# A change to a kernel

A Trainium2 kernel in raw Bass. Each change is traced through the code before it is run; then its result is given, and at the end why.

## The inputs

From the reference program:

~~~python
kernel_name = 'mk_dlrm_tower_d1_rec_r8_a581c6'
~~~

The reference program's inputs, by name, type and shape:

~~~text
r_dense_features: float32 [2048, 128]
ids: int32 [2048, 26]
tbl_0: float32 [1250, 128]
tbl_1: float32 [125000, 128]
tbl_2: float32 [12500, 128]
tbl_3: float32 [1250, 128]
tbl_4: float32 [1000, 128]
tbl_5: float32 [1250, 128]
tbl_6: float32 [1250, 128]
tbl_7: float32 [12500, 128]
tbl_8: float32 [1250, 128]
tbl_9: float32 [1000, 128]
tbl_10: float32 [1250, 128]
tbl_11: float32 [1000, 128]
tbl_12: float32 [1000, 128]
tbl_13: float32 [12500, 128]
tbl_14: float32 [1000, 128]
tbl_15: float32 [1250, 128]
tbl_16: float32 [1250, 128]
tbl_17: float32 [12500, 128]
tbl_18: float32 [12500, 128]
tbl_19: float32 [1250, 128]
tbl_20: float32 [1000, 128]
tbl_21: float32 [1000, 128]
tbl_22: float32 [1250, 128]
tbl_23: float32 [12500, 128]
tbl_24: float32 [12500, 128]
tbl_25: float32 [1000, 128]
W_top1: float32 [607, 512]
b_top1: float32 [512]
W_top2: float32 [512, 256]
b_top2: float32 [256]
W_top3: float32 [256, 1]
~~~

## The kernel

This version passes the check below.

~~~python
from contextlib import ExitStack
import concourse.bass as bass
from concourse import mybir
BATCH, FIELDS, DIM = 2048, 26, 128
VECTORS = FIELDS + 1
PAIRS = VECTORS * (VECTORS - 1) // 2
DELTAS = VECTORS // 2
PAD = 32
TILE = 128
TILES = 2
CHUNK = TILES * TILE
CHUNKS = BATCH // CHUNK
QUADS = 4
GROUPS = TILE // QUADS
CHUNK_GROUPS = CHUNK // QUADS
FIELDS_PER_BANK = 4
BATCHES = -(-VECTORS // FIELDS_PER_BANK)
GROUPS_PER_BANK = 4
GROUPS_PER_STEP = 2 * GROUPS_PER_BANK
STEPS = GROUPS // GROUPS_PER_STEP
HIDDEN1, HIDDEN2 = 512, 256
PAIR_TILES = 3
PAIR_ROWS = PAIRS // PAIR_TILES
WHOLE = PAIR_ROWS // VECTORS
REST = PAIR_ROWS - WHOLE * VECTORS
KTILES = PAIR_TILES + 1
MTILES1, MTILES2 = HIDDEN1 // 128, HIDDEN2 // 128
WRAP = VECTORS + DELTAS
def batch_fields(b):
    return range(b * FIELDS_PER_BANK, min((b + 1) * FIELDS_PER_BANK, VECTORS))
def pair_runs():
    for k in range(PAIR_TILES):
        for w in range(WHOLE):
            yield k, w * VECTORS, k * WHOLE + w + 1, 0, VECTORS
        yield k, WHOLE * VECTORS, DELTAS, k * REST, REST
def build(nc, dense, ids, tables, w1, b1, w2, b2, w3, out):
    fp32, int32 = mybir.dt.float32, mybir.dt.int32
    ALU, ACT = mybir.AluOpType, mybir.ActivationFunctionType
    scratch = nc.dram_tensor("scratch", (128, WRAP, CHUNK_GROUPS), fp32, kind="Internal").ap()
    w1_pairs = w1[0:PAIRS, :].rearrange("(k p) n -> p k n", p=PAIR_ROWS)
    with ExitStack() as ctx:
        def sb(name, shape, dt=fp32):
            return ctx.enter_context(nc.sbuf_tensor(name, shape, dt))
        def ps(name, shape):
            return ctx.enter_context(nc.psum_tensor(name, shape, fp32))
        def sem(name):
            return ctx.enter_context(nc.semaphore(name))
        identity = sb("identity", [128, 128])
        index = [sb(f"index{t}", [TILE, FIELDS], int32) for t in range(TILES)]
        rows = [sb(f"rows{t}", [TILE, VECTORS, DIM]) for t in range(TILES)]
        vectors = [sb(f"vectors{t}", [DIM, TILE, PAD]) for t in range(TILES)]
        products = sb("products", [128, VECTORS, CHUNK_GROUPS])
        features = sb("features", [128, KTILES, CHUNK])
        w1_sb = sb("w1_sb", [128, KTILES, HIDDEN1])
        w1_again = sb("w1_again", [128, HIDDEN1])
        w2_sb = sb("w2_sb", [128, MTILES1, HIDDEN2])
        w3_sb = sb("w3_sb", [128, MTILES2])
        b1_sb = sb("b1_sb", [128, MTILES1])
        b2_sb = sb("b2_sb", [128, MTILES2])
        hidden1 = sb("hidden1", [128, MTILES1, CHUNK])
        hidden2 = sb("hidden2", [128, MTILES2, CHUNK])
        y_sb = sb("y_sb", [1, BATCH])
        transposed = ps("transposed", [128, 2, FIELDS_PER_BANK, TILE])
        gram = ps("gram", [128, 2, 2, 512])
        mlp = ps("mlp", [128, 2, 2, CHUNK])
        ids_loaded = [sem(f"ids_loaded{t}") for t in range(TILES)]
        dense_loaded = [sem(f"dense_loaded{t}") for t in range(TILES)]
        rows_loaded = [[sem(f"rows_loaded{t}_{b}") for b in range(BATCHES)] for t in range(TILES)]
        identity_made = sem("identity_made")
        pads_zeroed = sem("pads_zeroed")
        weights_loaded = sem("weights_loaded")
        weights_summed = sem("weights_summed")
        batch_transposed = sem("batch_transposed")
        batch_kept = sem("batch_kept")
        step_multiplied = sem("step_multiplied")
        step_kept = sem("step_kept")
        scratch_written = sem("scratch_written")
        pairs_loaded = sem("pairs_loaded")
        layer_multiplied = sem("layer_multiplied")
        layer_kept = sem("layer_kept")
        out_written = sem("out_written")
        TR = TILES * BATCHES
        GR = TILES * STEPS
        SCRATCH_DMAS = 2
        PAIR_DMAS = len(list(pair_runs()))
        WEIGHT_DMAS = 7
        LAYER = 4
        block = ctx.enter_context(nc.Block())
        @block.sync
        def _(sp):
            def load_tile(at, t):
                sp.dma_start(index[t][:, :], ids[bass.ds(at, TILE), :]).then_inc(ids_loaded[t], 16)
                sp.dma_start(rows[t][:, 0, :], dense[bass.ds(at, TILE), :]).then_inc(dense_loaded[t], 16)
            def reorder(chunk):
                sp.wait_ge(step_kept, chunk * GR + (2 + GR))
                sp.dma_start(scratch[:, 0:VECTORS, :], products[:, :, :]).then_inc(scratch_written, 16)
                sp.dma_start(scratch[:, VECTORS:WRAP, :], products[:, 0:WRAP - VECTORS, :])\
                    .then_inc(scratch_written, 16)
                sp.wait_ge(scratch_written, 16 * SCRATCH_DMAS + chunk * (16 * SCRATCH_DMAS))
                for k, row, delta, i, count in pair_runs():
                    pairs = bass.AP(scratch.tensor, i * WRAP * CHUNK_GROUPS + (i + delta) * CHUNK_GROUPS,
                                    [[(WRAP + 1) * CHUNK_GROUPS, count],
                                     [PAD * WRAP * CHUNK_GROUPS, QUADS], [1, CHUNK_GROUPS]])
                    into = features[row:row + count, k, :].rearrange("p (q g) -> p q g", q=QUADS)
                    sp.dma_start(into, pairs).then_inc(pairs_loaded, 16)
            for t in range(TILES):
                load_tile(t * TILE, t)
            with sp.Fori(0, CHUNKS - 1) as c:
                for t in range(TILES):
                    at = sp.snap(c * CHUNK + (CHUNK + t * TILE))
                    sp.wait_ge(batch_transposed, c * TR + (t + 1) * BATCHES)
                    load_tile(at, t)
                reorder(c)
            reorder(CHUNKS - 1)
            sp.wait_ge(layer_kept, LAYER * CHUNKS)
            sp.dma_start(out.rearrange("b o -> o b"), y_sb[:, :]).then_inc(out_written, 16)
            sp.wait_ge(out_written, 16)
        @block.gpsimd
        def _(pool):
            nc.gpsimd.memset(identity[:, :], 0.0).then_inc(identity_made, 1)
            pool.wait_ge(identity_made, 1)
            nc.gpsimd.affine_select(out=identity[:, :], in_=identity[:, :], compare_op=ALU.not_equal, fill=1.0,
                                    base=0, pattern=[[-1, 128]], channel_multiplier=1).then_inc(identity_made, 1)
            def gather(t, b):
                for v in batch_fields(b):
                    if v:
                        pool.indirect_dma_start(
                            rows[t][:, v, :], None, tables[v - 1][:, :],
                            bass.IndirectOffsetOnAxis(ap=index[t][:, v - 1:v], axis=0),
                        ).then_inc(rows_loaded[t][b], 16)
            for t in range(TILES):
                pool.wait_ge(ids_loaded[t], 16)
                for b in range(BATCHES):
                    gather(t, b)
            batches = pool.alloc_register("batches")
            pool.reg_mov(batches, 1)
            with pool.Fori(0, CHUNKS - 1) as c:
                for t in range(TILES):
                    for b in range(BATCHES):
                        count = pool.snap(batches)
                        if b == 0:
                            pool.wait_ge(ids_loaded[t], c * 16 + 32)
                        pool.wait_ge(batch_transposed, count)
                        pool.reg_add(batches, batches, 1)
                        gather(t, b)
        @block.tensor
        def _(pe):
            pe.wait_ge(identity_made, 2)
            pe.wait_ge(pads_zeroed, TILES)
            def transpose_batch(c, t, b):
                n = t * BATCHES + b
                fields = batch_fields(b)
                gathers = len(fields) - (b == 0)
                pe.wait_ge(rows_loaded[t][b], c * (16 * gathers) + 16 * gathers)
                if b == 0:
                    pe.wait_ge(dense_loaded[t], c * 16 + 16)
                pe.wait_ge(batch_kept, c * TR + (n + 1))
                for v in fields:
                    last = nc.tensor.transpose(transposed[:, n % 2, v % FIELDS_PER_BANK, :],
                                               rows[t][:, v, :], identity[:, :])
                last.then_inc(batch_transposed, 1)
            def multiply_step(c, t, s):
                n = t * STEPS + s
                if s == 0:
                    pe.wait_ge(batch_kept, c * TR + ((t + 1) * BATCHES + 2))
                pe.wait_ge(step_kept, c * GR + (n + 1))
                for g in range(GROUPS_PER_STEP):
                    at = (s * GROUPS_PER_STEP + g) * QUADS
                    bank, col = divmod(g, GROUPS_PER_BANK)
                    col *= QUADS * VECTORS
                    four = vectors[t][:, at:at + QUADS, :]
                    last = nc.tensor.matmul(gram[:, n % 2, bank, col:col + QUADS * VECTORS],
                                            four.rearrange("d s v -> d (s v)"), four[:, :, 0:VECTORS],
                                            start=True, stop=True)
                last.then_inc(step_multiplied, 1)
            def layers(c):
                pe.wait_ge(pairs_loaded, c * (16 * PAIR_DMAS) + 16 * PAIR_DMAS)
                for m in range(MTILES1):
                    for k in range(KTILES):
                        height = PAIR_ROWS if k < PAIR_TILES else DIM
                        last = nc.tensor.matmul(mlp[:, m // 2, m % 2, :],
                                                w1_sb[0:height, k, m * 128:(m + 1) * 128],
                                                features[0:height, k, :], start=(k == 0), stop=(k == KTILES - 1))
                    if m % 2:
                        last.then_inc(layer_multiplied, 1)
                pe.wait_ge(layer_kept, c * LAYER + 2)
                for m in range(MTILES2):
                    for k in range(MTILES1):
                        last = nc.tensor.matmul(mlp[:, 0, m, :], w2_sb[:, k, m * 128:(m + 1) * 128],
                                                hidden1[:, k, :], start=(k == 0), stop=(k == MTILES1 - 1))
                last.then_inc(layer_multiplied, 1)
                pe.wait_ge(layer_kept, c * LAYER + 3)
                for k in range(MTILES2):
                    last = nc.tensor.matmul(mlp[0:1, 1, 0, :], w3_sb[:, k:k + 1], hidden2[:, k, :],
                                            start=(k == 0), stop=(k == MTILES2 - 1))
                last.then_inc(layer_multiplied, 1)
            pe.wait_ge(weights_loaded, 16 * WEIGHT_DMAS)
            pe.wait_ge(weights_summed, 1)
            with pe.Fori(0, CHUNKS) as c:
                for t in range(TILES):
                    for b in range(BATCHES):
                        transpose_batch(c, t, b)
                    for s in range(STEPS):
                        multiply_step(c, t, s)
                layers(c)
        @block.vector
        def _(dve):
            for t in range(TILES):
                nc.vector.memset(vectors[t][:, :, VECTORS:PAD], 0.0).then_inc(pads_zeroed, 1)
            dve.sem_inc(batch_kept, 2)
            dve.wait_ge(weights_loaded, 16 * WEIGHT_DMAS)
            nc.vector.tensor_tensor(w1_sb[:, PAIR_TILES, :], w1_sb[:, PAIR_TILES, :], w1_again[:, :], ALU.add)\
                .then_inc(weights_summed, 1)
            with dve.Fori(0, CHUNKS) as c:
                for t in range(TILES):
                    for b in range(BATCHES):
                        n = t * BATCHES + b
                        fields = batch_fields(b)
                        dve.wait_ge(batch_transposed, c * TR + (n + 1))
                        if b == 0:
                            nc.vector.tensor_copy(
                                features[:, PAIR_TILES, :]
                                .rearrange("d (q t g) -> d t g q", q=QUADS, t=TILES)[:, t, :, :],
                                transposed[:, n % 2, 0, :].rearrange("d (g q) -> d g q", q=QUADS))
                        nc.vector.tensor_copy(
                            vectors[t][:, :, fields[0]:fields[-1] + 1].rearrange("d s v -> d v s"),
                            transposed[:, n % 2, 0:len(fields), :]).then_inc(batch_kept, 1)
        @block.scalar
        def _(act):
            act.sem_inc(step_kept, 2)
            for into, source in (
                (w1_sb[0:PAIR_ROWS, 0:PAIR_TILES, :], w1_pairs),
                (w1_sb[:, PAIR_TILES, :], w1[PAIRS:PAIRS + DIM, :]),
                (w1_again[:, :], w1[PAIRS + DIM:PAIRS + 2 * DIM, :]),
                (w2_sb[:, :, :], w2.rearrange("(k p) n -> p k n", p=128)),
                (w3_sb[:, :], w3),
                (b1_sb[:, :], b1),
                (b2_sb[:, :], b2),
            ):
                act.dma_start(into, source).then_inc(weights_loaded, 16)
            act.wait_ge(weights_loaded, 16 * WEIGHT_DMAS)
            with act.Fori(0, CHUNKS) as c:
                for t in range(TILES):
                    for s in range(STEPS):
                        n = t * STEPS + s
                        first = t * GROUPS + s * GROUPS_PER_STEP
                        act.wait_ge(step_multiplied, c * GR + (n + 1))
                        for q in range(QUADS):
                            part = slice(PAD * q, PAD * (q + 1))
                            block_q = gram[part, n % 2, :, 0:GROUPS_PER_BANK * QUADS * VECTORS]\
                                .rearrange("p b (g x) -> p b g x", g=GROUPS_PER_BANK)[:, :, :, q * VECTORS:(q + 1) * VECTORS]
                            into = products[part, :, first:first + GROUPS_PER_STEP]\
                                .rearrange("p j (b g) -> p b g j", b=2)
                            last = nc.scalar.activation(into, block_q, ACT.Copy)
                        last.then_inc(step_kept, 1)
                for half in range(2):
                    act.wait_ge(layer_multiplied, c * LAYER + (half + 1))
                    for m in range(2 * half, 2 * half + 2):
                        last = nc.scalar.activation(hidden1[:, m, :], mlp[:, half, m % 2, :], ACT.Relu,
                                                    bias=b1_sb[:, m:m + 1])
                    last.then_inc(layer_kept, 1)
                act.wait_ge(layer_multiplied, c * LAYER + 3)
                for m in range(MTILES2):
                    last = nc.scalar.activation(hidden2[:, m, :], mlp[:, 0, m, :], ACT.Relu, bias=b2_sb[:, m:m + 1])
                last.then_inc(layer_kept, 1)
                act.wait_ge(layer_multiplied, c * LAYER + 4)
                nc.scalar.activation(
                    y_sb[:, bass.ds(c * CHUNK, CHUNK)].rearrange("o (t g q) -> o q t g", t=TILES, q=QUADS),
                    mlp[0:1, 1, 0, :].rearrange("o (q t g) -> o q t g", q=QUADS, t=TILES),
                    ACT.Copy).then_inc(layer_kept, 1)
def _w1_order():
    at = {}
    for a in range(VECTORS):
        for b in range(a + 1, VECTORS):
            at[a, b] = DIM + len(at)
    order = []
    for _, _, delta, first, count in pair_runs():
        for i in range(first, first + count):
            j = (i + delta) % VECTORS
            order.append(at[min(i, j), max(i, j)])
    return order + list(range(DIM)) + list(range(DIM + PAIRS, DIM + PAIRS + DIM))
def kernel(**inputs):
    import numpy as _np
    import concourse.bacc as _bacc
    from concourse import mybir as _mybir
    from concourse.bass_utils import run_bass_kernel_spmd as _run
    nc = _bacc.Bacc("TRN2", target_bir_lowering=False, num_devices=1)
    arrays = {}
    def declare(name, a):
        arrays[f"in_{name}_dram"] = _np.ascontiguousarray(a)
        return nc.dram_tensor(f"in_{name}_dram", a.shape, _mybir.dt.from_np(a.dtype), kind="ExternalInput").ap()
    dense = declare("dense", inputs["r_dense_features"])
    ids = declare("ids", inputs["ids"])
    tables = [declare(f"tbl_{f}", inputs[f"tbl_{f}"]) for f in range(FIELDS)]
    w1 = declare("w1", _np.asarray(inputs["W_top1"])[_w1_order()])
    def columns(name):
        return declare(name, _np.asarray(inputs[name]).reshape(-1, 128).T)
    rest = [columns("b_top1"), declare("W_top2", inputs["W_top2"]), columns("b_top2"), columns("W_top3")]
    out = nc.dram_tensor("out_0_dram", (BATCH, 1), _mybir.dt.float32, kind="ExternalOutput").ap()
    build(nc, dense, ids, tables, w1, *rest, out)
    r = _run(nc, [arrays], core_ids=[0])
    return r.results[0]["out_0_dram"]
~~~

## The check

Each version is built for the chip and then run in the instruction-level simulator with its race detector on. The run must end, and the outputs must be finite and agree with the reference within bounds. A version can fail by a data race, a semaphore race, a deadlock, NaN or inf, wrong values, a read of memory that it has not written, or a refusal by the build. The simulator fills memory that was never written with NaN and refuses most reads of bytes that still belong to an earlier tile. The race detector takes semaphore waits and drains, with what follows from them, as order. Queue order serves between TensorE's matmuls and transposes, except in the row-tile case below; on another engine it does not order a compute instruction's write after an earlier compute instruction's read, whatever the distance. It also counts as data races, when nothing orders them, two engines on one PSUM bank and 32-partition quadrant, reads included; two matmuls from different row tiles of one tiling mode into one bank and quadrant; and two Pool instructions in which different Q7 cores both read or both write the same 16 partitions, the cores being counted from each operand's start partition. A wait on an engine's compute instruction covers its earlier compute instructions. Most reads of SBUF or PSUM bytes last written under another tensor's name are refused, padding included.

## Change 1, to the kernel above

~~~diff
--- before.py
+++ after.py
@@ -1,8 +1,17 @@
 from contextlib import ExitStack
 import concourse.bass as bass
 from concourse import mybir
-BATCH, FIELDS, DIM = 2048, 26, 128
+BATCH, DIM = 2048, 128
+ROWS = (1250, 125000, 12500, 1250, 1000, 1250, 1250, 12500, 1250, 1000, 1250, 1000, 1000, 12500, 1000, 1250,
+        1250, 12500, 12500, 1250, 1000, 1000, 1250, 12500, 12500, 1000)
+FIELDS = len(ROWS)
+SHORT = 1000
+GATHERED = [f for f in range(FIELDS) if ROWS[f] != SHORT]
+ONE_HOT = [f for f in range(FIELDS) if ROWS[f] == SHORT]
+PARTS = 8
+PART_ROWS = SHORT // PARTS
 VECTORS = FIELDS + 1
+TRANSPOSED = 1 + len(GATHERED)
 PAIRS = VECTORS * (VECTORS - 1) // 2
 DELTAS = VECTORS // 2
 PAD = 32
@@ -13,31 +22,33 @@
 QUADS = 4
 GROUPS = TILE // QUADS
 CHUNK_GROUPS = CHUNK // QUADS
-FIELDS_PER_BANK = 4
-BATCHES = -(-VECTORS // FIELDS_PER_BANK)
-GROUPS_PER_BANK = 4
-GROUPS_PER_STEP = 2 * GROUPS_PER_BANK
-STEPS = GROUPS // GROUPS_PER_STEP
+BANK = 512
+BATCH_VECTORS = BANK // TILE
+BATCHES = -(-TRANSPOSED // BATCH_VECTORS)
+HOT_FIELDS = BANK // CHUNK
+HOT_BATCHES = -(-len(ONE_HOT) // HOT_FIELDS)
+HOT_BUFFERS = 4
+BANK_GROUPS = 4
+STEP_GROUPS = 2 * BANK_GROUPS
+STEPS = GROUPS // STEP_GROUPS
+STEP_FIELDS = 2 * BANK // CHUNK
+INDEX_STEPS = len(ONE_HOT) // STEP_FIELDS
 HIDDEN1, HIDDEN2 = 512, 256
 PAIR_TILES = 3
 PAIR_ROWS = PAIRS // PAIR_TILES
-WHOLE = PAIR_ROWS // VECTORS
-REST = PAIR_ROWS - WHOLE * VECTORS
 KTILES = PAIR_TILES + 1
 MTILES1, MTILES2 = HIDDEN1 // 128, HIDDEN2 // 128
-WRAP = VECTORS + DELTAS
-def batch_fields(b):
-    return range(b * FIELDS_PER_BANK, min((b + 1) * FIELDS_PER_BANK, VECTORS))
-def pair_runs():
-    for k in range(PAIR_TILES):
-        for w in range(WHOLE):
-            yield k, w * VECTORS, k * WHOLE + w + 1, 0, VECTORS
-        yield k, WHOLE * VECTORS, DELTAS, k * REST, REST
+STAGES = 4
+WRAP = VECTORS + DELTAS - 1
+SLOT = QUADS * CHUNK_GROUPS
+SLOTS = VECTORS * WRAP + (VECTORS + 1) * (VECTORS - 1) + 1
+FIRST_SLOT = VECTORS * (WRAP - DELTAS)
+def batch_vectors(b):
+    return range(b * BATCH_VECTORS, min((b + 1) * BATCH_VECTORS, TRANSPOSED))
 def build(nc, dense, ids, tables, w1, b1, w2, b2, w3, out):
-    fp32, int32 = mybir.dt.float32, mybir.dt.int32
+    fp32, fp32r, fp16, int32 = mybir.dt.float32, mybir.dt.float32r, mybir.dt.float16, mybir.dt.int32
     ALU, ACT = mybir.AluOpType, mybir.ActivationFunctionType
-    scratch = nc.dram_tensor("scratch", (128, WRAP, CHUNK_GROUPS), fp32, kind="Internal").ap()
-    w1_pairs = w1[0:PAIRS, :].rearrange("(k p) n -> p k n", p=PAIR_ROWS)
+    scratch = nc.dram_tensor("scratch", (SLOTS, QUADS, CHUNK_GROUPS), fp32, kind="Internal").ap()
     with ExitStack() as ctx:
         def sb(name, shape, dt=fp32):
             return ctx.enter_context(nc.sbuf_tensor(name, shape, dt))
@@ -46,9 +57,18 @@
         def sem(name):
             return ctx.enter_context(nc.semaphore(name))
         identity = sb("identity", [128, 128])
+        identity16 = sb("identity16", [128, 128], fp16)
+        row_of_int = sb("row_of_int", [128, PARTS], int32)
+        row_of = sb("row_of", [128, PARTS])
+        ids_sb = sb("ids_sb", [TILE, BATCH // TILE, FIELDS], int32)
         index = [sb(f"index{t}", [TILE, FIELDS], int32) for t in range(TILES)]
-        rows = [sb(f"rows{t}", [TILE, VECTORS, DIM]) for t in range(TILES)]
-        vectors = [sb(f"vectors{t}", [DIM, TILE, PAD]) for t in range(TILES)]
+        hot_ids = sb("hot_ids", [TILE, TILES, len(ONE_HOT)], fp16)
+        hot_ids_all = sb("hot_ids_all", [128, len(ONE_HOT), CHUNK])
+        one_hot = sb("one_hot", [PART_ROWS, HOT_BUFFERS, PARTS, CHUNK], fp32r)
+        high = sb("high", [PART_ROWS, len(ONE_HOT), PARTS, DIM], fp32r)
+        low = sb("low", [PART_ROWS, len(ONE_HOT), PARTS, DIM], fp32r)
+        rows = [sb(f"rows{t}", [TILE, TRANSPOSED, DIM]) for t in range(TILES)]
+        vectors = sb("vectors", [DIM, CHUNK, PAD])
         products = sb("products", [128, VECTORS, CHUNK_GROUPS])
         features = sb("features", [128, KTILES, CHUNK])
         w1_sb = sb("w1_sb", [128, KTILES, HIDDEN1])
@@ -60,121 +80,206 @@
         hidden1 = sb("hidden1", [128, MTILES1, CHUNK])
         hidden2 = sb("hidden2", [128, MTILES2, CHUNK])
         y_sb = sb("y_sb", [1, BATCH])
-        transposed = ps("transposed", [128, 2, FIELDS_PER_BANK, TILE])
-        gram = ps("gram", [128, 2, 2, 512])
+        stage = [sb(f"stage{n}", [128, PARTS, DIM]) for n in range(2)] + [
+            x[:, :, :].rearrange("p k (h d) -> p (k h) d", d=DIM) for x in (features, hidden1)]
+        moved = ps("moved", [128, 2, BANK])
+        gram = ps("gram", [128, 2, 2, BANK])
         mlp = ps("mlp", [128, 2, 2, CHUNK])
-        ids_loaded = [sem(f"ids_loaded{t}") for t in range(TILES)]
+        ids_loaded = sem("ids_loaded")
         dense_loaded = [sem(f"dense_loaded{t}") for t in range(TILES)]
+        table_loaded = [sem(f"table_loaded{n}") for n in range(STAGES)]
+        weights_loaded = sem("weights_loaded")
+        constants_made = sem("constants_made")
+        identity16_made = sem("identity16_made")
+        index_ready = [sem(f"index_ready{t}") for t in range(TILES)]
+        hot_ids_ready = sem("hot_ids_ready")
         rows_loaded = [[sem(f"rows_loaded{t}_{b}") for b in range(BATCHES)] for t in range(TILES)]
-        identity_made = sem("identity_made")
-        pads_zeroed = sem("pads_zeroed")
-        weights_loaded = sem("weights_loaded")
+        high_made = sem("high_made")
+        low_made = sem("low_made")
+        rows_numbered = sem("rows_numbered")
         weights_summed = sem("weights_summed")
-        batch_transposed = sem("batch_transposed")
+        dense_kept = sem("dense_kept")
+        one_hot_made = sem("one_hot_made")
+        batch_ready = sem("batch_ready")
         batch_kept = sem("batch_kept")
-        step_multiplied = sem("step_multiplied")
+        step_ready = sem("step_ready")
         step_kept = sem("step_kept")
         scratch_written = sem("scratch_written")
         pairs_loaded = sem("pairs_loaded")
-        layer_multiplied = sem("layer_multiplied")
+        layer_ready = sem("layer_ready")
         layer_kept = sem("layer_kept")
         out_written = sem("out_written")
-        TR = TILES * BATCHES
-        GR = TILES * STEPS
-        SCRATCH_DMAS = 2
-        PAIR_DMAS = len(list(pair_runs()))
-        WEIGHT_DMAS = 7
+        CHUNK_BATCHES = TILES * BATCHES + HOT_BATCHES
+        CHUNK_STEPS = TILES * STEPS + INDEX_STEPS
+        assert CHUNK_BATCHES % 2 == CHUNK_STEPS % 2 == HOT_BATCHES % 2 == INDEX_STEPS % 2 == 0
+        SCRATCH_DMAS = 2 * QUADS
+        WEIGHTS = 7
         LAYER = 4
+        CONSTANTS = 5
+        def tile_batch(t, b):
+            return HOT_BATCHES + t * BATCHES + b
+        def hot_batch(n):
+            return HOT_BATCHES + TILES * BATCHES + n
+        def tile_step(t, s):
+            return INDEX_STEPS + t * (STEPS + INDEX_STEPS) + s
+        def index_step(n):
+            return INDEX_STEPS + STEPS + n
+        def chunks(engine, chunk):
+            chunk(0, True, False)
+            with engine.Fori(1, CHUNKS - 1) as c:
+                chunk(c, False, False)
+            chunk(CHUNKS - 1, False, True)
         block = ctx.enter_context(nc.Block())
         @block.sync
         def _(sp):
-            def load_tile(at, t):
-                sp.dma_start(index[t][:, :], ids[bass.ds(at, TILE), :]).then_inc(ids_loaded[t], 16)
+            def load_dense(at, t):
                 sp.dma_start(rows[t][:, 0, :], dense[bass.ds(at, TILE), :]).then_inc(dense_loaded[t], 16)
-            def reorder(chunk):
-                sp.wait_ge(step_kept, chunk * GR + (2 + GR))
-                sp.dma_start(scratch[:, 0:VECTORS, :], products[:, :, :]).then_inc(scratch_written, 16)
-                sp.dma_start(scratch[:, VECTORS:WRAP, :], products[:, 0:WRAP - VECTORS, :])\
-                    .then_inc(scratch_written, 16)
-                sp.wait_ge(scratch_written, 16 * SCRATCH_DMAS + chunk * (16 * SCRATCH_DMAS))
-                for k, row, delta, i, count in pair_runs():
-                    pairs = bass.AP(scratch.tensor, i * WRAP * CHUNK_GROUPS + (i + delta) * CHUNK_GROUPS,
-                                    [[(WRAP + 1) * CHUNK_GROUPS, count],
-                                     [PAD * WRAP * CHUNK_GROUPS, QUADS], [1, CHUNK_GROUPS]])
-                    into = features[row:row + count, k, :].rearrange("p (q g) -> p q g", q=QUADS)
-                    sp.dma_start(into, pairs).then_inc(pairs_loaded, 16)
+            def load_table(n):
+                sp.dma_start(stage[n % STAGES][0:PART_ROWS, :, :],
+                             tables[ONE_HOT[n]].rearrange("(p k) d -> p k d", k=PARTS))\
+                    .then_inc(table_loaded[n % STAGES], 16)
+            sp.dma_start(ids_sb[:, :, :], ids.rearrange("(t p) f -> p t f", p=TILE)).then_inc(ids_loaded, 16)
+            for n in range(STAGES):
+                load_table(n)
             for t in range(TILES):
-                load_tile(t * TILE, t)
-            with sp.Fori(0, CHUNKS - 1) as c:
-                for t in range(TILES):
-                    at = sp.snap(c * CHUNK + (CHUNK + t * TILE))
-                    sp.wait_ge(batch_transposed, c * TR + (t + 1) * BATCHES)
-                    load_tile(at, t)
-                reorder(c)
-            reorder(CHUNKS - 1)
+                load_dense(t * TILE, t)
+            for n in range(STAGES, len(ONE_HOT)):
+                sp.wait_ge(low_made, n - STAGES + 1)
+                load_table(n)
+            for into, source in (
+                (w1_sb[0:PAIR_ROWS, 0:PAIR_TILES, :], w1[0:PAIRS, :].rearrange("(k p) n -> p k n", p=PAIR_ROWS)),
+                (w1_sb[:, PAIR_TILES, :], w1[PAIRS:PAIRS + DIM, :]),
+                (w1_again[:, :], w1[PAIRS + DIM:PAIRS + 2 * DIM, :]),
+                (w2_sb[:, :, :], w2.rearrange("(k p) n -> p k n", p=128)),
+                (w3_sb[:, :], w3),
+                (b1_sb[:, :], b1),
+                (b2_sb[:, :], b2),
+            ):
+                sp.dma_start(into, source).then_inc(weights_loaded, 16)
+            def chunk(c, first, last):
+                if not last:
+                    for t in range(TILES):
+                        at = c * CHUNK + (CHUNK + t * TILE)
+                        if not first:
+                            at = sp.snap(at)
+                        sp.wait_ge(batch_ready, c * CHUNK_BATCHES + (tile_batch(t, 0) + 1))
+                        load_dense(at, t)
+                sp.wait_ge(step_kept, c * CHUNK_STEPS + (2 + tile_step(1, STEPS)))
+                for q in range(QUADS):
+                    part = slice(PAD * q, PAD * q + VECTORS)
+                    for first_column, slot in ((0, VECTORS * (WRAP - VECTORS + 1)), (VECTORS - DELTAS, 0)):
+                        into = bass.AP(scratch.tensor, slot * SLOT + q * CHUNK_GROUPS,
+                                       [[(VECTORS + 1) * SLOT, VECTORS], [VECTORS * SLOT, VECTORS - first_column],
+                                        [1, CHUNK_GROUPS]])
+                        sp.dma_start(into, products[part, first_column:VECTORS, :]).then_inc(scratch_written, 16)
+                sp.wait_ge(scratch_written, c * (16 * SCRATCH_DMAS) + 16 * SCRATCH_DMAS)
+                sp.dma_start(features[0:PAIR_ROWS, 0:PAIR_TILES, :],
+                             scratch[FIRST_SLOT:FIRST_SLOT + PAIRS, :, :]
+                             .rearrange("(k p) q g -> p k (q g)", p=PAIR_ROWS)).then_inc(pairs_loaded, 16)
+            chunks(sp, chunk)
             sp.wait_ge(layer_kept, LAYER * CHUNKS)
             sp.dma_start(out.rearrange("b o -> o b"), y_sb[:, :]).then_inc(out_written, 16)
             sp.wait_ge(out_written, 16)
         @block.gpsimd
         def _(pool):
-            nc.gpsimd.memset(identity[:, :], 0.0).then_inc(identity_made, 1)
-            pool.wait_ge(identity_made, 1)
+            nc.gpsimd.memset(identity[:, :], 0.0).then_inc(constants_made, 1)
+            nc.gpsimd.iota(row_of_int[:, :], pattern=[[1, PARTS]], base=0, channel_multiplier=PARTS)\
+                .then_inc(constants_made, 1)
+            nc.gpsimd.memset(vectors[:, 0:TILE, VECTORS:PAD], 0.0).then_inc(constants_made, 1)
+            nc.gpsimd.memset(vectors[:, TILE:CHUNK, VECTORS:PAD], 0.0).then_inc(constants_made, 1)
+            pool.wait_ge(constants_made, CONSTANTS - 1)
             nc.gpsimd.affine_select(out=identity[:, :], in_=identity[:, :], compare_op=ALU.not_equal, fill=1.0,
-                                    base=0, pattern=[[-1, 128]], channel_multiplier=1).then_inc(identity_made, 1)
+                                    base=0, pattern=[[-1, 128]], channel_multiplier=1).then_inc(constants_made, 1)
             def gather(t, b):
-                for v in batch_fields(b):
+                for v in batch_vectors(b):
                     if v:
+                        f = GATHERED[v - 1]
                         pool.indirect_dma_start(
-                            rows[t][:, v, :], None, tables[v - 1][:, :],
-                            bass.IndirectOffsetOnAxis(ap=index[t][:, v - 1:v], axis=0),
+                            rows[t][:, v, :], None, tables[f][:, :],
+                            bass.IndirectOffsetOnAxis(ap=index[t][:, f:f + 1], axis=0),
                         ).then_inc(rows_loaded[t][b], 16)
             for t in range(TILES):
-                pool.wait_ge(ids_loaded[t], 16)
+                pool.wait_ge(index_ready[t], 1)
                 for b in range(BATCHES):
                     gather(t, b)
             batches = pool.alloc_register("batches")
-            pool.reg_mov(batches, 1)
-            with pool.Fori(0, CHUNKS - 1) as c:
+            pool.reg_mov(batches, tile_batch(0, 0) + 1)
+            with pool.Fori(1, CHUNKS) as c:
                 for t in range(TILES):
                     for b in range(BATCHES):
                         count = pool.snap(batches)
                         if b == 0:
-                            pool.wait_ge(ids_loaded[t], c * 16 + 32)
-                        pool.wait_ge(batch_transposed, count)
-                        pool.reg_add(batches, batches, 1)
+                            pool.wait_ge(index_ready[t], c + 1)
+                        pool.wait_ge(batch_ready, count)
+                        at_end = t == TILES - 1 and b == BATCHES - 1
+                        pool.reg_add(batches, batches, 1 + (HOT_BATCHES if at_end else 0))
                         gather(t, b)
         @block.tensor
         def _(pe):
-            pe.wait_ge(identity_made, 2)
-            pe.wait_ge(pads_zeroed, TILES)
             def transpose_batch(c, t, b):
-                n = t * BATCHES + b
-                fields = batch_fields(b)
-                gathers = len(fields) - (b == 0)
+                n = tile_batch(t, b)
+                batch = batch_vectors(b)
+                gathers = len(batch) - (b == 0)
                 pe.wait_ge(rows_loaded[t][b], c * (16 * gathers) + 16 * gathers)
                 if b == 0:
                     pe.wait_ge(dense_loaded[t], c * 16 + 16)
-                pe.wait_ge(batch_kept, c * TR + (n + 1))
-                for v in fields:
-                    last = nc.tensor.transpose(transposed[:, n % 2, v % FIELDS_PER_BANK, :],
-                                               rows[t][:, v, :], identity[:, :])
-                last.then_inc(batch_transposed, 1)
-            def multiply_step(c, t, s):
-                n = t * STEPS + s
-                if s == 0:
-                    pe.wait_ge(batch_kept, c * TR + ((t + 1) * BATCHES + 2))
-                pe.wait_ge(step_kept, c * GR + (n + 1))
-                for g in range(GROUPS_PER_STEP):
-                    at = (s * GROUPS_PER_STEP + g) * QUADS
-                    bank, col = divmod(g, GROUPS_PER_BANK)
-                    col *= QUADS * VECTORS
-                    four = vectors[t][:, at:at + QUADS, :]
-                    last = nc.tensor.matmul(gram[:, n % 2, bank, col:col + QUADS * VECTORS],
-                                            four.rearrange("d s v -> d (s v)"), four[:, :, 0:VECTORS],
-                                            start=True, stop=True)
-                last.then_inc(step_multiplied, 1)
+                pe.wait_ge(batch_kept, c * CHUNK_BATCHES + (n + 1))
+                for m, v in enumerate(batch):
+                    last = nc.tensor.transpose(moved[:, n % 2, m * TILE:(m + 1) * TILE], rows[t][:, v, :],
+                                               identity[:, :])
+                last.then_inc(batch_ready, 1)
+            def multiply(c, t):
+                pe.wait_ge(batch_kept, c * CHUNK_BATCHES + (2 + tile_batch(t, BATCHES)))
+                for s in range(STEPS):
+                    n = tile_step(t, s)
+                    pe.wait_ge(step_kept, c * CHUNK_STEPS + (n + 1))
+                    for g in range(STEP_GROUPS):
+                        at = t * TILE + (s * STEP_GROUPS + g) * QUADS
+                        bank, col = divmod(g, BANK_GROUPS)
+                        col *= QUADS * VECTORS
+                        four = vectors[:, at:at + QUADS, :]
+                        last = nc.tensor.matmul(gram[:, n % 2, bank, col:col + QUADS * VECTORS],
+                                                four.rearrange("d s v -> d (s v)"), four[:, :, 0:VECTORS],
+                                                start=True, stop=True)
+                    last.then_inc(step_ready, 1)
+            def broadcast_indices(c, n0):
+                pe.wait_ge(hot_ids_ready, c + 1)
+                for s in range(INDEX_STEPS):
+                    n = n0 + s
+                    if isinstance(c, int) and c == 0:
+                        pe.wait_ge(step_kept, n + 1)
+                    else:
+                        pe.wait_ge(step_kept, c * CHUNK_STEPS + (n + 1 - CHUNK_STEPS))
+                    for m in range(STEP_FIELDS):
+                        h = s * STEP_FIELDS + m
+                        bank, col = divmod(m * CHUNK, BANK)
+                        for t in range(TILES):
+                            last = nc.tensor.matmul(gram[:, n % 2, bank, col + t * TILE:col + (t + 1) * TILE],
+                                                    hot_ids[:, t, h:h + 1].broadcast_to([TILE, 128]),
+                                                    identity16[:, :], start=True, stop=True)
+                    last.then_inc(step_ready, 1)
+            def look_up(c, n0):
+                for h in range(len(ONE_HOT)):
+                    if isinstance(c, int) and c == 0:
+                        kept = n0 + h // HOT_FIELDS + 1
+                        pe.wait_ge(low_made, h + 1)
+                    else:
+                        kept = c * CHUNK_BATCHES + (n0 + h // HOT_FIELDS + 1 - CHUNK_BATCHES)
+                    if h % HOT_FIELDS == 0:
+                        pe.wait_ge(batch_kept, kept)
+                    pe.wait_ge(one_hot_made, c * len(ONE_HOT) + (h + 1))
+                    n, m = n0 + h // HOT_FIELDS, h % HOT_FIELDS
+                    for part in (high, low):
+                        for k in range(PARTS):
+                            last = nc.tensor.matmul(moved[:, n % 2, m * CHUNK:(m + 1) * CHUNK], part[:, h, k, :],
+                                                    one_hot[:, h % HOT_BUFFERS, k, :],
+                                                    start=(part is high and k == 0),
+                                                    stop=(part is low and k == PARTS - 1))
+                    if m == HOT_FIELDS - 1:
+                        last.then_inc(batch_ready, 1)
             def layers(c):
-                pe.wait_ge(pairs_loaded, c * (16 * PAIR_DMAS) + 16 * PAIR_DMAS)
+                pe.wait_ge(pairs_loaded, c * 16 + 16)
+                pe.wait_ge(dense_kept, c + 1)
                 for m in range(MTILES1):
                     for k in range(KTILES):
                         height = PAIR_ROWS if k < PAIR_TILES else DIM
@@ -182,102 +287,198 @@
                                                 w1_sb[0:height, k, m * 128:(m + 1) * 128],
                                                 features[0:height, k, :], start=(k == 0), stop=(k == KTILES - 1))
                     if m % 2:
-                        last.then_inc(layer_multiplied, 1)
+                        last.then_inc(layer_ready, 1)
                 pe.wait_ge(layer_kept, c * LAYER + 2)
                 for m in range(MTILES2):
                     for k in range(MTILES1):
                         last = nc.tensor.matmul(mlp[:, 0, m, :], w2_sb[:, k, m * 128:(m + 1) * 128],
                                                 hidden1[:, k, :], start=(k == 0), stop=(k == MTILES1 - 1))
-                last.then_inc(layer_multiplied, 1)
+                last.then_inc(layer_ready, 1)
                 pe.wait_ge(layer_kept, c * LAYER + 3)
                 for k in range(MTILES2):
                     last = nc.tensor.matmul(mlp[0:1, 1, 0, :], w3_sb[:, k:k + 1], hidden2[:, k, :],
                                             start=(k == 0), stop=(k == MTILES2 - 1))
-                last.then_inc(layer_multiplied, 1)
-            pe.wait_ge(weights_loaded, 16 * WEIGHT_DMAS)
-            pe.wait_ge(weights_summed, 1)
-            with pe.Fori(0, CHUNKS) as c:
-                for t in range(TILES):
-                    for b in range(BATCHES):
-                        transpose_batch(c, t, b)
-                    for s in range(STEPS):
-                        multiply_step(c, t, s)
-                layers(c)
+                last.then_inc(layer_ready, 1)
+            def chunk(c, first, last):
+                for b in range(BATCHES):
+                    transpose_batch(c, 0, b)
+                multiply(c, 0)
+                if not last:
+                    broadcast_indices(c + 1, index_step(0))
+                if first:
+                    pe.wait_ge(weights_summed, 1)
+                else:
+                    layers(c - 1)
+                for b in range(BATCHES):
+                    transpose_batch(c, 1, b)
+                multiply(c, 1)
+                if not last:
+                    look_up(c + 1, hot_batch(0))
+            pe.wait_ge(identity16_made, 1)
+            broadcast_indices(0, 0)
+            look_up(0, 0)
+            chunks(pe, chunk)
+            layers(CHUNKS - 1)
         @block.vector
         def _(dve):
+            def ready_index(tile, t):
+                nc.vector.tensor_copy(index[t][:, :], ids_sb[:, tile, :]).then_inc(index_ready[t], 1)
+            def ready_hot_ids(tiles):
+                runs = []
+                for h, f in enumerate(ONE_HOT):
+                    if runs and ONE_HOT[runs[-1][0]] + runs[-1][1] == f:
+                        runs[-1][1] += 1
+                    else:
+                        runs.append([h, 1])
+                for h, count in runs:
+                    last = nc.vector.tensor_copy(hot_ids[:, :, h:h + count],
+                                                 ids_sb[:, tiles, ONE_HOT[h]:ONE_HOT[h] + count])
+                last.then_inc(hot_ids_ready, 1)
+            def make_one_hot(h):
+                for k in range(PARTS):
+                    last = nc.vector.tensor_scalar(one_hot[:, h % HOT_BUFFERS, k, :], hot_ids_all[0:PART_ROWS, h, :],
+                                                   row_of[0:PART_ROWS, k:k + 1], None, ALU.is_equal)
+                last.then_inc(one_hot_made, 1)
+            def keep_tile(c, t):
+                for b in range(BATCHES):
+                    n = tile_batch(t, b)
+                    batch = batch_vectors(b)
+                    dve.wait_ge(batch_ready, c * CHUNK_BATCHES + (n + 1))
+                    nc.vector.tensor_copy(
+                        vectors[:, t * TILE:(t + 1) * TILE, batch[0]:batch[-1] + 1].rearrange("d s v -> d v s"),
+                        moved[:, n % 2, 0:len(batch) * TILE].rearrange("d (v s) -> d v s", s=TILE))\
+                        .then_inc(batch_kept, 1)
+            def keep_hot(c, n0, j):
+                n = n0 + j
+                if isinstance(c, int) and c == 0:
+                    dve.wait_ge(batch_ready, n + 1)
+                else:
+                    dve.wait_ge(batch_ready, c * CHUNK_BATCHES + (n + 1 - CHUNK_BATCHES))
+                v = TRANSPOSED + j * HOT_FIELDS
+                nc.vector.tensor_copy(vectors[:, :, v:v + HOT_FIELDS].rearrange("d s v -> d v s"),
+                                      moved[:, n % 2, :].rearrange("d (v s) -> d v s", s=CHUNK)).then_inc(batch_kept, 1)
+            def keep_lookups(c, n0):
+                made = HOT_BUFFERS
+                for j in range(HOT_BATCHES):
+                    keep_hot(c, n0, j)
+                    for _ in range(HOT_FIELDS):
+                        if made < len(ONE_HOT):
+                            make_one_hot(made)
+                            made += 1
+            def split(h):
+                dve.wait_ge(high_made, h + 1)
+                nc.vector.tensor_tensor(low[:, h, :, :], stage[h % STAGES][0:PART_ROWS, :, :],
+                                        high[:, h, :, :].bitcast(fp32), ALU.subtract).then_inc(low_made, 1)
+            dve.sem_inc(batch_kept, 2)
+            dve.wait_ge(ids_loaded, 16)
             for t in range(TILES):
-                nc.vector.memset(vectors[t][:, :, VECTORS:PAD], 0.0).then_inc(pads_zeroed, 1)
-            dve.sem_inc(batch_kept, 2)
-            dve.wait_ge(weights_loaded, 16 * WEIGHT_DMAS)
+                ready_index(t, t)
+            ready_hot_ids(slice(0, TILES))
+            dve.wait_ge(constants_made, CONSTANTS)
+            nc.vector.tensor_copy(row_of[:, :], row_of_int[:, :]).then_inc(rows_numbered, 1)
+            nc.vector.tensor_copy(identity16[:, :], identity[:, :]).then_inc(identity16_made, 1)
+            dve.wait_ge(rows_numbered, 1)
+            for h in range(HOT_BUFFERS):
+                split(h)
+                if h % STEP_FIELDS == 0:
+                    dve.wait_ge(step_kept, 2 + h // STEP_FIELDS + 1)
+                make_one_hot(h)
+            for h in range(HOT_BUFFERS, len(ONE_HOT)):
+                split(h)
+            dve.wait_ge(step_kept, 2 + INDEX_STEPS)
+            keep_lookups(0, 0)
+            dve.wait_ge(weights_loaded, 16 * WEIGHTS)
             nc.vector.tensor_tensor(w1_sb[:, PAIR_TILES, :], w1_sb[:, PAIR_TILES, :], w1_again[:, :], ALU.add)\
                 .then_inc(weights_summed, 1)
-            with dve.Fori(0, CHUNKS) as c:
-                for t in range(TILES):
-                    for b in range(BATCHES):
-                        n = t * BATCHES + b
-                        fields = batch_fields(b)
-                        dve.wait_ge(batch_transposed, c * TR + (n + 1))
-                        if b == 0:
-                            nc.vector.tensor_copy(
-                                features[:, PAIR_TILES, :]
-                                .rearrange("d (q t g) -> d t g q", q=QUADS, t=TILES)[:, t, :, :],
-                                transposed[:, n % 2, 0, :].rearrange("d (g q) -> d g q", q=QUADS))
-                        nc.vector.tensor_copy(
-                            vectors[t][:, :, fields[0]:fields[-1] + 1].rearrange("d s v -> d v s"),
-                            transposed[:, n % 2, 0:len(fields), :]).then_inc(batch_kept, 1)
+            def chunk(c, first, last):
+                if not last:
+                    tile = c * TILES + TILES
+                    if not first:
+                        tile = dve.snap(tile)
+                    ready_hot_ids(slice(tile, tile + TILES) if first else bass.ds(tile, TILES))
+                keep_tile(c, 0)
+                if not last:
+                    ready_index(tile if first else bass.ds(tile, 1), 0)
+                    dve.wait_ge(step_kept, c * CHUNK_STEPS + (2 + index_step(INDEX_STEPS)))
+                    for h in range(HOT_BUFFERS):
+                        make_one_hot(h)
+                keep_tile(c, 1)
+                if not last:
+                    ready_index(tile + 1 if first else bass.ds(tile + 1, 1), 1)
+                dve.wait_ge(batch_kept, c * CHUNK_BATCHES + (2 + tile_batch(1, BATCHES)))
+                nc.vector.tensor_copy(features[:, PAIR_TILES, :].rearrange("d (q g) -> d q g", q=QUADS),
+                                      vectors[:, :, 0].rearrange("d (g q) -> d q g", q=QUADS)).then_inc(dense_kept, 1)
+                if not last:
+                    keep_lookups(c + 1, hot_batch(0))
+            chunks(dve, chunk)
         @block.scalar
         def _(act):
             act.sem_inc(step_kept, 2)
-            for into, source in (
-                (w1_sb[0:PAIR_ROWS, 0:PAIR_TILES, :], w1_pairs),
-                (w1_sb[:, PAIR_TILES, :], w1[PAIRS:PAIRS + DIM, :]),
-                (w1_again[:, :], w1[PAIRS + DIM:PAIRS + 2 * DIM, :]),
-                (w2_sb[:, :, :], w2.rearrange("(k p) n -> p k n", p=128)),
-                (w3_sb[:, :], w3),
-                (b1_sb[:, :], b1),
-                (b2_sb[:, :], b2),
-            ):
-                act.dma_start(into, source).then_inc(weights_loaded, 16)
-            act.wait_ge(weights_loaded, 16 * WEIGHT_DMAS)
-            with act.Fori(0, CHUNKS) as c:
-                for t in range(TILES):
-                    for s in range(STEPS):
-                        n = t * STEPS + s
-                        first = t * GROUPS + s * GROUPS_PER_STEP
-                        act.wait_ge(step_multiplied, c * GR + (n + 1))
-                        for q in range(QUADS):
-                            part = slice(PAD * q, PAD * (q + 1))
-                            block_q = gram[part, n % 2, :, 0:GROUPS_PER_BANK * QUADS * VECTORS]\
-                                .rearrange("p b (g x) -> p b g x", g=GROUPS_PER_BANK)[:, :, :, q * VECTORS:(q + 1) * VECTORS]
-                            into = products[part, :, first:first + GROUPS_PER_STEP]\
-                                .rearrange("p j (b g) -> p b g j", b=2)
-                            last = nc.scalar.activation(into, block_q, ACT.Copy)
-                        last.then_inc(step_kept, 1)
+            def keep_indices(c, n0):
+                for s in range(INDEX_STEPS):
+                    n = n0 + s
+                    if isinstance(c, int) and c == 0:
+                        act.wait_ge(step_ready, n + 1)
+                    else:
+                        act.wait_ge(step_ready, c * CHUNK_STEPS + (n + 1 - CHUNK_STEPS))
+                    nc.scalar.activation(
+                        hot_ids_all[:, s * STEP_FIELDS:(s + 1) * STEP_FIELDS, :].rearrange("p f s -> p (f s)"),
+                        gram[:, n % 2, :, :].rearrange("p b x -> p (b x)"), ACT.Copy).then_inc(step_kept, 1)
+            def keep_products(c, t):
+                for s in range(STEPS):
+                    n = tile_step(t, s)
+                    first = t * GROUPS + s * STEP_GROUPS
+                    act.wait_ge(step_ready, c * CHUNK_STEPS + (n + 1))
+                    for q in range(QUADS):
+                        part = slice(PAD * q, PAD * (q + 1))
+                        same = gram[part, n % 2, :, 0:BANK_GROUPS * QUADS * VECTORS]\
+                            .rearrange("p b (g x) -> p b g x", g=BANK_GROUPS)[:, :, :, q * VECTORS:(q + 1) * VECTORS]
+                        into = products[part, ::-1, first:first + STEP_GROUPS].rearrange("p j (b g) -> p b g j", b=2)
+                        last = nc.scalar.activation(into, same, ACT.Copy)
+                    last.then_inc(step_kept, 1)
+            def keep_layers(c, at):
                 for half in range(2):
-                    act.wait_ge(layer_multiplied, c * LAYER + (half + 1))
+                    act.wait_ge(layer_ready, c * LAYER + (half + 1))
                     for m in range(2 * half, 2 * half + 2):
                         last = nc.scalar.activation(hidden1[:, m, :], mlp[:, half, m % 2, :], ACT.Relu,
                                                     bias=b1_sb[:, m:m + 1])
                     last.then_inc(layer_kept, 1)
-                act.wait_ge(layer_multiplied, c * LAYER + 3)
+                act.wait_ge(layer_ready, c * LAYER + 3)
                 for m in range(MTILES2):
                     last = nc.scalar.activation(hidden2[:, m, :], mlp[:, 0, m, :], ACT.Relu, bias=b2_sb[:, m:m + 1])
                 last.then_inc(layer_kept, 1)
-                act.wait_ge(layer_multiplied, c * LAYER + 4)
+                act.wait_ge(layer_ready, c * LAYER + 4)
                 nc.scalar.activation(
-                    y_sb[:, bass.ds(c * CHUNK, CHUNK)].rearrange("o (t g q) -> o q t g", t=TILES, q=QUADS),
-                    mlp[0:1, 1, 0, :].rearrange("o (q t g) -> o q t g", q=QUADS, t=TILES),
-                    ACT.Copy).then_inc(layer_kept, 1)
+                    y_sb[:, bass.ds(at, CHUNK)].rearrange("o (g q) -> o q g", q=QUADS),
+                    mlp[0:1, 1, 0, :].rearrange("o (q g) -> o q g", q=QUADS), ACT.Copy).then_inc(layer_kept, 1)
+            def chunk(c, first, last):
+                if not first:
+                    act.wait_ge(scratch_written, c * (16 * SCRATCH_DMAS))
+                keep_products(c, 0)
+                if not last:
+                    keep_indices(c + 1, index_step(0))
+                if not first:
+                    keep_layers(c - 1, c * CHUNK - CHUNK)
+                keep_products(c, 1)
+            keep_indices(0, 0)
+            for h in range(len(ONE_HOT)):
+                act.wait_ge(table_loaded[h % STAGES], 16 * (h // STAGES + 1))
+                nc.scalar.activation(high[:, h, :, :], stage[h % STAGES][0:PART_ROWS, :, :], ACT.Copy)\
+                    .then_inc(high_made, 1)
+            act.wait_ge(weights_loaded, 16 * WEIGHTS)
+            chunks(act, chunk)
+            keep_layers(CHUNKS - 1, (CHUNKS - 1) * CHUNK)
 def _w1_order():
     at = {}
     for a in range(VECTORS):
         for b in range(a + 1, VECTORS):
             at[a, b] = DIM + len(at)
+    reference = [0] + [f + 1 for f in GATHERED + ONE_HOT]
     order = []
-    for _, _, delta, first, count in pair_runs():
-        for i in range(first, first + count):
-            j = (i + delta) % VECTORS
-            order.append(at[min(i, j), max(i, j)])
+    for delta in range(DELTAS, 0, -1):
+        for i in range(VECTORS):
+            a, b = reference[i], reference[(i + delta) % VECTORS]
+            order.append(at[min(a, b), max(a, b)])
     return order + list(range(DIM)) + list(range(DIM + PAIRS, DIM + PAIRS + DIM))
 def kernel(**inputs):
     import numpy as _np
~~~

### Trace

1. The diff, hunk by hunk.
 - Constants: 8 `ONE_HOT` fields and 18 `GATHERED`, so `TRANSPOSED` 19, `BATCHES` 5, `HOT_BATCHES` 4, `STEPS` 4, `INDEX_STEPS` 2 and `CHUNKS` 8. The scratch becomes a skewed slot array.
 - Buffers: `one_hot`, `high`, `low` (fp32r), `hot_ids`, `hot_ids_all`, one `vectors`, `stage` (two of the four views lie on `features` and `hidden1`), PSUM `moved`.
 - Semaphores and numbering: `tile_step`, `index_step`, `tile_batch`, `hot_batch`, and `chunks` with its first/last peel.
 - SP: ids, tables, weights, eight scratch writes and one pairs load per chunk.
 - Pool: constants, and gathers of 18 fields.
 - PE: transposes, index broadcast, one-hot lookup, and layers delayed by a chunk.
 - DVE: index copies, one-hots, the high/low split, keeps.
 - Activation: `keep_indices`, `keep_products`, `keep_layers`.
 - Host: weight order.

2. Space. Bytes per partition: constants and ids 2736; `hot_ids_all` 8192; `one_hot`, `high`, `low` 98304; `rows` 19456; `vectors` 32768; `products` 6912; `features` 4096; weights and biases 8192+2048+4096+32; `hidden1` 4096; `hidden2` 2048; `y_sb` 8192; two stages 8192. The total is 209360. The Trainium skill's SBUF page leaves about 208 KiB, so about 3,500 bytes remain, more than padding the small tensors costs. PSUM is `moved` 2 banks, `gram` 4, `mlp` 2: exactly 8.

3. Scratch slots. Are any written twice by unordered DMAs? Writes land at 28i+27J. The first set has J = 13..39, the second (13 columns, `VECTORS - first_column`) J = 0..12. The residue mod 27 fixes i, so no slot repeats. The read starts at 702: residue i gives J = 26-i, which is vector 13+i, or i-14 past the wrap, matching delta 13. Every slot read has been written. The next chunk's writes wait for `step_kept` of tile 1, behind `layers(c - 1)` and its `pairs_loaded` wait. Closed.

4. Stage aliases. Can the features pairs load overtake the split of h=6, which reads the same bytes? `look_up(0, 0)` waits `low_made` up to 8 before any product, and SP waits for products. `load_table(n)` waits `low_made` n-3, and `split` waits `high_made`, so both readers are finished. The alias is a view of the same tensor, so the name is unchanged.

5. One-hot buffers. `make_one_hot(4)` writes buffer 0 after `keep_hot` j=0, which waits for the batch holding h=0 and h=1. The next chunk's h=0..3 follow j=3, which covers h=7. `hot_ids_all` is overwritten only after PE's `multiply(c, 0)`, which waited on `batch_kept` increments later than DVE's last one-hot read. Ids up to 999 are exact in fp16.

6. Batch numbering. Initial hot batches are 0..3; chunk 0 tiles take 4..8 and 9..13; the next hot batches are 14..17; chunk 1 tile 0 starts at 18 = 14 + 4. Pool's register starts at 5 and gains 10+4 per chunk, matching `CHUNK_BATCHES` 14. In the last chunk the omitted hot batches come after both tiles, so no later number shifts.

7. Dense path. Does DVE's read of `vectors[:, :, 0]` precede its own write in the next chunk with order? PE's next transposes wait on `batch_kept` values that include later hot keeps, and DVE then waits `batch_ready`. A wait on a later DVE instruction covers the read. Closed.

8. Step numbering, early trips. Initial index steps are 0 and 1. In chunk 0, tile 0 takes `tile_step(0, s)` = 2..5, index steps 6 and 7, tile 1 `tile_step(1, s)` = 8..11. Chunk 1 tile 0 starts at 12. `act.sem_inc(step_kept, 2)` plus one per kept step makes the wait G+1 mean that steps 0..G-2 are kept. For chunk 0 tile 1, G = 8 wants 9; with indices kept, 2+8 = 10 is available. The middle trip c=3 is the same plus 30.

9. Step numbering, last trip. The peel runs chunk 0, then 1..6, then `chunk(CHUNKS - 1, False, True)`. The old loops use an exclusive end, so c=7 runs once. Steps before it: 2 initial + 7 × 10 = 72. Here `if not last: broadcast_indices(c + 1, index_step(0))` is skipped on PE, and `if not last: keep_indices(...)` on Activation. Tile 0 adds four steps, so 76 kept and `step_kept` = 78.

10. Does anything compensate for the two omitted steps, which lie between the tiles? PE's `multiply(7, 1)` uses `n = tile_step(t, s)` = 2 + 1*(4+2) + 0 = 8 and waits `step_kept, c * CHUNK_STEPS + (n + 1)` = 70 + 9 = 79. The semaphore tops out at 78 until another step is kept. `step_kept` is incremented only by the opening `sem_inc`, `keep_indices` and `keep_products`. `tile_step` takes no `last`.

11. The other side. Activation finishes `keep_layers(6, ...)`, then `keep_products(7, 1)` waits `step_ready` ≥ 70+9 = 79, while PE has posted 76. PE posts no more until its own wait passes. The two wait on each other. SP's wait, 70 + 2 + 12 = 84, is also beyond the largest possible total, 2 + 72 + 8 = 82, so it could never pass either.

12. Could PE be held before that point instead? `layers(6)` waits `pairs_loaded` 112 and `dense_kept` 7, both reached in chunk 6; its `layer_kept` waits are served by Activation before tile 1. The tile 1 transposes use batch numbers that are still right, since the hot batches come last. Execution therefore reaches `multiply(7, 1)`.

13. Weighing. Space, scratch skew, aliases and buffer reuse close on printed lines. The last chunk leaves out two index steps in the middle of the numbering while tile 1 and SP still count them. That stop is certain on every schedule, so the forecast is a hang in the eighth chunk, at PE's wait for 79 with the semaphore at 78.

Verdict before the run: it deadlocks (chance of passing: 3 in 100).

### Result

The version deadlocked.

~~~text
DeadlockException: Deadlock detected!
simulate(): machine quiescent with 52 timeline(s) still parked — deadlock:
  core 0 I-140: parked on SemWait { wait: SyncWait { sync_type: semaphore, id: 132, ant_name: Some("step_kept"), wait_mode: sem_ge_imm, wait_value: Some(84), wait_reg: None }, receive_overhead_ns: 0 }
  core 0 I-1460: parked on SemWait { wait: SyncWait { sync_type: semaphore, id: 132, ant_name: Some("step_kept"), wait_mode: sem_ge_imm, wait_value: Some(79), wait_reg: None }, receive_overhead_ns: 29 }
  core 0 I-2174: parked on SemWait { wait: SyncWait { sync_type: semaphore, id: 131, ant_name: Some("step_ready"), wait_mode: sem_ge_imm, wait_value: Some(79), wait_reg: None }, receive_overhead_ns: 8 }
[cut]
~~~

## Trying a fix

Steps 9 to 11 found it: `step_kept` 79 is PE's wait in `multiply(7, 1)`, `step_ready` 79 Activation's in `keep_products(7, 1)`, `step_kept` 84 SP's. `tile_step` must leave out the two index steps in the last chunk for all three engines. The printed message is cut.

~~~diff
--- before.py
+++ after.py
@@ -121,6 +121,6 @@
         def hot_batch(n):
             return HOT_BATCHES + TILES * BATCHES + n
-        def tile_step(t, s):
-            return INDEX_STEPS + t * (STEPS + INDEX_STEPS) + s
+        def tile_step(t, s, last=False):
+            return INDEX_STEPS + t * (STEPS + (0 if last else INDEX_STEPS)) + s
         def index_step(n):
             return INDEX_STEPS + STEPS + n
@@ -165,5 +165,5 @@
                         sp.wait_ge(batch_ready, c * CHUNK_BATCHES + (tile_batch(t, 0) + 1))
                         load_dense(at, t)
-                sp.wait_ge(step_kept, c * CHUNK_STEPS + (2 + tile_step(1, STEPS)))
+                sp.wait_ge(step_kept, c * CHUNK_STEPS + (2 + tile_step(1, STEPS, last)))
                 for q in range(QUADS):
                     part = slice(PAD * q, PAD * q + VECTORS)
@@ -229,8 +229,8 @@
                                                identity[:, :])
                 last.then_inc(batch_ready, 1)
-            def multiply(c, t):
+            def multiply(c, t, last_chunk=False):
                 pe.wait_ge(batch_kept, c * CHUNK_BATCHES + (2 + tile_batch(t, BATCHES)))
                 for s in range(STEPS):
-                    n = tile_step(t, s)
+                    n = tile_step(t, s, last_chunk)
                     pe.wait_ge(step_kept, c * CHUNK_STEPS + (n + 1))
                     for g in range(STEP_GROUPS):
@@ -312,5 +312,5 @@
                 for b in range(BATCHES):
                     transpose_batch(c, 1, b)
-                multiply(c, 1)
+                multiply(c, 1, last)
                 if not last:
                     look_up(c + 1, hot_batch(0))
@@ -425,7 +425,7 @@
                         hot_ids_all[:, s * STEP_FIELDS:(s + 1) * STEP_FIELDS, :].rearrange("p f s -> p (f s)"),
                         gram[:, n % 2, :, :].rearrange("p b x -> p (b x)"), ACT.Copy).then_inc(step_kept, 1)
-            def keep_products(c, t):
+            def keep_products(c, t, last_chunk=False):
                 for s in range(STEPS):
-                    n = tile_step(t, s)
+                    n = tile_step(t, s, last_chunk)
                     first = t * GROUPS + s * STEP_GROUPS
                     act.wait_ge(step_ready, c * CHUNK_STEPS + (n + 1))
@@ -460,5 +460,5 @@
                 if not first:
                     keep_layers(c - 1, c * CHUNK - CHUNK)
-                keep_products(c, 1)
+                keep_products(c, 1, last)
             keep_indices(0, 0)
             for h in range(len(ONE_HOT)):
~~~

In chunk 7, tile 1 now takes n = 6 to 9. PE first waits for `step_kept` 77 with 78 present, Activation for `step_ready` 77, which PE then posts, and SP for 82, the final total. `INDEX_STEPS` is even, so `n % 2` still picks the same `gram` half, and earlier chunks keep their numbers. No space is added. The remaining risk is a race or wrong value that the hang hid in the final layers or output. Chance of passing: 88 in 100.

The patched version passed the check.

The run confirms the renumbering: chunk 7 completes with waits of 77 on PE and Activation and 82 on SP, and outputs agree; the patched version was not run on a chip. The patch cures the fault and gives up no overlap and no part of the change. "must leave out" is too strong: the numbering could stay if, in the last chunk, PE added two to `step_ready` after `layers(c - 1)` and Activation added two to `step_kept` after `keep_products(c, 0)`. Added by PE right after `multiply(c, 0)`, they could let Activation's tile 0 wait pass too early.

## Why change 1 failed

The deciding rule: a `wait_ge` never passes if the increments it lacks are never made, or come only behind a wait that itself waits for it. Before the change, each trip of `Fori(0, CHUNKS)` on PE and Activation made all `GR` steps, and SP's peeled `reorder(CHUNKS - 1)` left no step out, so every target was met. A chip would hang too, since the Trainium skill's debugging page names unsatisfiable semaphore waits as a cause of hangs; not run.

The trace in hindsight. The forecast before the first run was right, and steps 9 to 11 decided it and hold. Recounted and matching: 209360 bytes, the roughly 3,500 left, slot 702, batches 14 to 17 with chunk 1 starting at 18, and `layers(6)` at 112. The deadlock settles that chunk 7's tile 1 is reached, as step 12 argued, and that the build accepts the version. The patched version settles, for the simulator, the scratch skew, the stage views on `features` and `hidden1`, and buffer reuse, which the patch leaves untouched.

To carry over. When a change makes one trip of a loop skip steps, recount every cumulative semaphore target after the skipped steps, on each engine that waits, against the increments that trip really makes. Steps skipped in the middle of the numbering shift later targets, while steps skipped at the very end of the numbering, after the last trip's other steps, do not.
